# A change to a kernel

A Trainium2 kernel in raw Bass. Each change is traced through the code before it is run; then its result is given, and at the end why.

## The inputs

From the reference program:

~~~python
kernel_name = 'mk_gps_d2_gnn_r32_f13a30'
~~~

The reference program's inputs, by name, type and shape:

~~~text
x: float32 [3125, 256]
src: int32 [50000]
dst: int32 [50000]
edge_weight: float32 [50000]
L0_gnn_weight: float32 [256, 256]
L0_mix_W_qk: float32 [2, 256, 256]
L0_mix_b_qk: float32 [2, 256]
L0_mix_W_v: float32 [256, 256]
L0_mix_b_v: float32 [256]
L0_mix_gamma: float32 [256]
L0_mix_beta: float32 [256]
L0_ffn_router_w: float32 [32, 256]
L0_ffn_router_b: float32 [32]
L0_ffn_W1: float32 [32, 256, 64]
L0_ffn_b1: float32 [32, 64]
L0_ffn_W2: float32 [32, 64, 256]
L0_ffn_b2: float32 [32, 256]
L1_gnn_W_in: float32 [256, 256]
L1_gnn_b_in: float32 [256]
L1_gnn_W_agg: float32 [3, 256, 256]
L1_gnn_W_self: float32 [3, 256, 256]
L1_gnn_b_hid: float32 [3, 256]
L1_gnn_W_out: float32 [256, 256]
L1_gnn_b_out: float32 [256]
L1_mix_W_qkv: float32 [256, 768]
L1_mix_b_qkv: float32 [768]
L1_mix_W_out: float32 [256, 256]
L1_mix_b_out: float32 [256]
L1_ffn_Wr: float32 [256, 8]
L1_ffn_br: float32 [8]
L1_ffn_W1: float32 [8, 256, 512]
L1_ffn_b1: float32 [8, 512]
L1_ffn_W2: float32 [8, 512, 256]
L1_ffn_b2: float32 [8, 256]
L1_ffn_gamma: float32 [256]
L1_ffn_beta: float32 [256]
~~~

## The kernel

This version passes the check below. Parts that the changes do not touch are left out, as marked.

~~~python
from contextlib import ExitStack
import concourse.bass as bass
from concourse import mybir
F32 = mybir.dt.float32
BF16 = mybir.dt.bfloat16
I32 = mybir.dt.int32
U32 = mybir.dt.uint32
ALU = mybir.AluOpType
ACT = mybir.ActivationFunctionType
AX = mybir.AxisListType.X
P = 128
N, D, E = 3125, 256, 50000
KD = D // P
T = -(-N // P)
TAIL = N - (T - 1) * P
NP = T * P
EC = -(-E // P)
EREST = E - (EC - 1) * P
U = 32
NT = -(-((E + T * (P - 1)) // P) // U) * U
RING = 16
MRING = 8
SLOTS = 4
AHEAD = 4
AW = D + 1
EX, H0 = 32, 64
FT = -(-((N + EX * (P - 1)) // P) // 8) * 8
EX1, H1 = 8, 512
J1 = 2 * H1 // P
EPS = 1e-5
CAPACITY = float(-(-N * 5 // (4 * EX1)))
CH = [(c * 512, min(512, N - c * 512)) for c in range(-(-N // 512))]
CHP = [(c * 512, min(512, NP - c * 512)) for c in range(-(-NP // 512))]
TG = [(0, 8), (8, 8), (16, 6), (22, 3)]
def gps_kernel(nc, x, src, dst, edge_weight, gnn0_W, mix0_Wqk, mix0_bqk, mix0_Wv, mix0_bv, mix0_gamma,
# ... lines 36 to 38 left out
    records_d = nc.dram_tensor("records_d", [P, NT, 3], F32).ap()
    rows_d = nc.dram_tensor("rows_d", [NP, D], F32).ap()
    xs_d = nc.dram_tensor("xs_d", [FT * P, D], F32).ap()
    ys_d = nc.dram_tensor("ys_d", [FT * P, D], F32).ap()
    with ExitStack() as ctx:
        def sb(name, shape, dt=F32):
            return ctx.enter_context(nc.sbuf_tensor(name, shape, dt))
        sems = {}
        def sem(name):
            if name not in sems:
                sems[name] = ctx.enter_context(nc.semaphore(name))
            return sems[name]
        x_sb = sb("x_sb", [P, T, D])
        rows = sb("rows", [P, T, D])
        xT = sb("xT", [P, KD, NP])
        hT = sb("hT", [P, KD, NP])
        vals = sb("vals", [P, T, D])
# ... lines 56 to 73 left out
        ones = sb("ones", [P, P])
# ... lines 75 to 78 left out
        stats = sb("stats", [P, T, 6])
# ... lines 80 to 82 left out
        banks = [ctx.enter_context(nc.psum_tensor(f"bank{i}", [P, 512], F32)) for i in range(8)]
        def cols(a, n):
            return small[:, a:a + n]
# ... lines 86 to 88 left out
        kmax, ksum, kinv = cols(240, 2), cols(242, 2), cols(244, 2)
# ... lines 90 to 96 left out
        EP = EC + 1
# ... lines 98 to 101 left out
        EQ = EP // 4
# ... lines 103 to 140 left out
        WT = oh[:, :, :].rearrange("p a b -> p (a b)").rearrange("p (w k n) -> p w k n", w=2, k=KD)
# ... lines 142 to 153 left out
        def pt(ap):
            return ap.rearrange("(t p) d -> p t d", p=P)
        def kp(ap):
            return ap.rearrange("(k p) n -> p k n", p=P)
        def row(ap):
            return ap.rearrange("(a n) -> a n", a=1)
        def tw(t):
            return P if t < T - 1 else TAIL
        @block.sync
        def _(sp):
# ... lines 164 to 169 left out
            sp.wait_ge(sem("x_pad_set"), 1)
            sp.dma_start(x_sb[:, 0:T - 1, :], pt(x[0:(T - 1) * P, :])).then_inc(sem("x_loaded"), 16)
            sp.dma_start(x_sb[0:TAIL, T - 1, :], x[(T - 1) * P:N, :]).then_inc(sem("x_loaded"), 16)
            w = sem("w_block0")
            sp.dma_start(W0V[:, :, 0:D], kp(gnn0_W)).then_inc(w, 16)
            sp.dma_start(W0V[:, :, D:2 * D], kp(mix0_Wv)).then_inc(w, 16)
            sp.dma_start(Wk, kp(mix0_Wqk[1])).then_inc(w, 16)
            sp.dma_start(Wq, kp(mix0_Wqk[0])).then_inc(w, 16)
            sp.dma_start(colb[:, 0:2], mix0_bqk[1].rearrange("(k p) -> p k", p=P), allow_slow_non_contiguous=True).then_inc(w, 16)
            sp.dma_start(colb[:, 2:4], mix0_bqk[0].rearrange("(k p) -> p k", p=P), allow_slow_non_contiguous=True).then_inc(w, 16)
            sp.dma_start(colb[:, 4:6], mix0_gamma.rearrange("(k p) -> p k", p=P), allow_slow_non_contiguous=True).then_inc(w, 16)
            sp.dma_start(colb[:, 6:8], mix0_beta.rearrange("(k p) -> p k", p=P), allow_slow_non_contiguous=True).then_inc(w, 16)
            sp.dma_start(bcast[:, :], row(mix0_bv).to_broadcast([P, D])).then_inc(w, 16)
            sp.dma_start(rw, ffn0_rw).then_inc(w, 16)
            sp.dma_start(rowb[0:1, 0:EX], row(ffn0_rb)).then_inc(w, 16)
            for a, n in TG:
                sp.wait_ge(sem("rows_ready"), a + n)
                sp.dma_start(pt(rows_d)[:, a:a + n, :], rows[:, a:a + n, :]).then_inc(sem("rows_stored"), 16)
            sp.wait_ge(sem("sort_part0"), 16 * (8 * (EC // U) + EC % U))
            for q in (1, 2, 3):
                sp.wait_ge(sem(f"sort_part{q}"), 16 + 16 * 8 * (EC // U))
            sp.dma_start(recs[:, 0:NT, :], records_d).then_inc(sem("recs_loaded"), 16)
            sp.wait_ge(sem("acc_zero"), 1)
            xs_flat = xs_d.rearrange("(p a) d -> p (a d)", p=P)
# ... lines 194 to 200 left out
            def load_tile(n, s):
                e = sp.value_load(eidx[32:33, bass.ds(n, 1)], min_val=0, max_val=EX - 1)
                f = sem(f"f_loaded{s % 4}")
                sp.dma_start(f_w1[:, s % 4], ffn0_W1[bass.ds(e, 1)].rearrange("a (k p) n -> p (a k) n", p=P)).then_inc(f, 16)
                sp.dma_start(f_w2[:, s, :], ffn0_W2[bass.ds(e, 1)].rearrange("a p n -> (a p) n")).then_inc(f, 16)
# ... lines 206 to 221 left out
            for l in range(3):
# ... lines 223 to 228 left out
                for a, n in TG:
                    sp.wait_ge(sem("rows_ready"), (l + 1) * T + a + n)
                    sp.dma_start(pt(rows_d)[:, a:a + n, :], rows[:, a:a + n, :]).then_inc(sem("rows_stored"), 16)
            sp.wait_ge(sem("lin_taken"), 7 * T)
            sp.dma_start(top[:, 64:80].rearrange("p (k e) -> p k e", e=EX1), kp(ffn1_Wr)).then_inc(sem("wr_loaded"), 16)
            sp.dma_start(rowb[0:1, 512:520], row(ffn1_br)).then_inc(sem("wr_loaded"), 16)
# ... lines 235 to 238 left out
            for k in range(2):
# ... lines 240 to 243 left out
                sp.dma_start(colb[:, k * J1 // 2:(k + 1) * J1 // 2],
                             ffn1_b1[bass.ds(e, 1)].rearrange("a (j p) -> p (a j)", p=P),
                             allow_slow_non_contiguous=True).then_inc(w, 16)
                sp.dma_start(rowb[0:1, k * D:(k + 1) * D], ffn1_b2[bass.ds(e, 1)]).then_inc(w, 16)
            for c in range(9):
                sp.wait_ge(sem("out_ready"), c + 1)
                a, n = 3 * c, 3 if c < 8 else 0
                if n:
                    sp.dma_start(pt(out[a * P:(a + n) * P, :]), vals[:, a:a + n, :]).then_inc(sem("out_stored"), 16)
                else:
                    sp.dma_start(out[a * P:N, :], vals[0:TAIL, a, :]).then_inc(sem("out_stored"), 16)
            sp.wait_ge(sem("out_stored"), 16 * 9)
            sp.wait_ge(sem("rows_stored"), 16 * 4 * len(TG))
        @block.gpsimd
        def _(pool):
            c = sem("consts")
            nc.gpsimd.iota(iota[:, :], pattern=[[1, P]], base=0, channel_multiplier=0,
                           allow_small_or_imprecise_dtypes=True).then_inc(c, 1)
            pool.wait_ge(c, 1)
            nc.gpsimd.iota(iotaT, pattern=[[1, NT]], base=0, channel_multiplier=0,
                           allow_small_or_imprecise_dtypes=True).then_inc(c, 1)
            pool.wait_ge(c, 2)
            nc.gpsimd.iota(rowid[:, :], pattern=[[0, 1]], base=0, channel_multiplier=1,
                           allow_small_or_imprecise_dtypes=True).then_inc(c, 1)
            nc.gpsimd.memset(ones[:, :], 1.0).then_inc(c, 1)
            nc.gpsimd.memset(ident[:, :], 0.0).then_inc(c, 1)
            pool.wait_ge(c, 5)
            nc.gpsimd.affine_select(out=ident[:, :], in_=ident[:, :], compare_op=ALU.not_equal, fill=1.0, base=0,
                                    pattern=[[-1, P]], channel_multiplier=1).then_inc(c, 1)
            nc.gpsimd.affine_select(out=tri[:, :], in_=ones[:, :], compare_op=ALU.is_gt, fill=0.0, base=0,
                                    pattern=[[1, P]], channel_multiplier=-1).then_inc(c, 1)
            nc.gpsimd.tensor_scalar(rowok[:, :], rowid[:, :], float(TAIL), None, ALU.is_lt).then_inc(c, 1)
            copied = sem("sort_copied")
            def fill(h, j):
                nc.gpsimd.tensor_copy(idx[:, 8 * h:8 * h + 8], addr[:, bass.ds(j, 8)]).then_inc(copied, 1)
                nc.gpsimd.tensor_copy(srt[:, 8 * h:8 * h + 8, :], edge[:, bass.ds(j, 8), :]).then_inc(copied, 1)
            def scatter(u, rows_n, part):
                pool.indirect_dma_start(records_d.rearrange("p t c -> (p t) c"),
                                        bass.IndirectOffsetOnAxis(ap=idx[0:rows_n, u:u + 1], axis=0),
                                        srt[0:rows_n, u, :], None).then_inc(sem(f"sort_part{part}"), 16)
# ... lines 284 to 291 left out
            with pool.Fori(0, EC // U) as it:
                for q in range(4):
                    if q == 3:
                        pool.wait_ge(sem("edge_slots"), it + 2)
                    pool.wait_ge(sem(f"sort_part{(q + 1) % 4}"), it * 128 + (128 if q == 3 else 16))
                    fill((q + 1) % 4, it * U + 8 * q + 8)
                    pool.wait_ge(copied, it * 8 + (2 * q + 2))
# ... lines 299 to 304 left out
            def gathers(a):
                pool.wait_ge(sem("rows_stored"), 16 * len(TG) * (a + 1))
                with pool.Fori(0, NT // U) as it:
                    for q in range(U // 8):
                        pool.wait_ge(sem("gather_idx"), it * (U // 8) + (a * NT // 8 + q + 1))
                        for u in range(8 * q, 8 * q + 8):
                            if u % 4 == 0:
                                pool.wait_ge(sem("product"), it * U + (a * NT + u + 4 + U - RING))
                                pool.sem_inc(sem("turn"))
                            pool.indirect_dma_start(g[:, u % RING, 0:D], None, rows_d,
                                                    bass.IndirectOffsetOnAxis(ap=idx[:, u:u + 1], axis=0))\
                                .then_inc(sem(f"gathered{u % RING}"), 16)
                pool.wait_ge(sem("product"), U + (a + 1) * NT)
                pool.sem_inc(sem("agg_gathered"))
            gathers(0)
            pool.wait_ge(sem("zeros_stored"), 64)
            pool.wait_ge(sem("pos_ready"), 1)
            for t in range(T):
                pool.indirect_dma_start(xs_d, bass.IndirectOffsetOnAxis(ap=posI[0:tw(t), t:t + 1], axis=0),
                                        rows[0:tw(t), t, :], None).then_inc(sem("tokens_scattered"), 16)
            with pool.Fori(0, FT // 4) as it:
                for s in range(4):
                    pool.wait_ge(sem("f_y_ready"), it * 4 + (s + 3))
                    pool.sem_inc(sem("turn"))
                    pool.dma_start(ys_d[bass.ds((it * 4 + s) * P, P), :], f_y[:, s, :]).then_inc(sem(f"f_stored{s}"), 16)
            for s in range(4):
                pool.wait_ge(sem(f"f_stored{s}"), 16 * FT // 4)
            for t in range(T):
                pool.indirect_dma_start(vals[0:tw(t), t, :], None, ys_d,
                                        bass.IndirectOffsetOnAxis(ap=posI[0:tw(t), t:t + 1], axis=0))\
                    .then_inc(sem("tokens_back"), 16)
            for a in range(1, 4):
                gathers(a)
        @block.scalar
        def _(act):
            step = [0]
            def link(ins):
                step[0] += 1
                ins.then_inc(sem("act_step"), 1)
                act.wait_ge(sem("act_step"), step[0])
            def sqrt_of(k):
                act.wait_ge(sem("var_ready"), k + 1)
                nc.scalar.sqrt(ln[:, 1, :], ln[:, 0, :]).then_inc(sem("sqrt_ready"), 1)
            def take_transposed(s, dest, relu=False, rows_stage=None):
                for t in range(T + 2):
                    if t < T:
                        act.wait_ge(sem("tr_done"), s * T + t + 1)
                        nc.scalar.activation(dest[:, :, t * P:(t + 1) * P],
                                             banks[t % 2][:, 0:2 * P].rearrange("p (k n) -> p k n", k=KD),
                                             ACT.Relu if relu else ACT.Copy).then_inc(sem("tr_taken"), 1)
                    if rows_stage is not None and t >= 2:
                        act.wait_ge(sem("lin_done"), rows_stage * T + t - 1)
                        nc.scalar.copy(rows[:, t - 2, :], banks[4 + t % 2][:, 0:D]).then_inc(sem("lin_taken"), 1)
                        act.wait_ge(sem("lin_taken"), rows_stage * T + t - 1)
                        act.sem_inc(sem("rows_ready"), 1)
            def take_linearT(first, chunks, dest, bias):
                for e in range(KD):
                    for c, (a, n) in enumerate(chunks):
                        i = e * len(chunks) + c
                        act.wait_ge(sem("lt_done"), first + i + 1)
                        nc.scalar.activation(dest[:, e, a:a + n], banks[2 + i % 2][:, 0:n], ACT.Identity,
                                             bias=bias[:, e:e + 1]).then_inc(sem("lt_taken"), 1)
            def indices(a, it, parts):
                for q in parts:
                    act.wait_ge(sem("product"), it * U + (a * NT + 8 * q + 8))
                    nc.scalar.copy(idx[:, 8 * (q % 4):8 * (q % 4) + 8], recs[:, bass.ds(it * U + 8 * q, 8), 0])\
                        .then_inc(sem("gather_idx"), 1)
            def link_loop(ins, name, k, n, i):
                ins.then_inc(sem(name), 1)
                act.wait_ge(sem(name), k * n + (i + 1))
            def mix_first(k):
                act.wait_ge(sem("m_kv_done"), k + 1)
                nc.scalar.copy(s_x, xT[:, :, bass.ds(k * P, P)]).then_inc(sem("m_x"), 1)
                act.wait_ge(sem("m_proj"), k + 1)
                link_loop(nc.scalar.activation(s_junk, banks[2][:, 0:D], ACT.Copy, accum_out=m1[:, 0:1]), "m_link", k, 3, 0)
                link_loop(nc.scalar.mul(m1[:, 1:2], m1[:, 0:1], -1.0 / D), "m_link", k, 3, 1)
                nc.scalar.activation(s_k2, banks[2][:, 0:D], ACT.Square, bias=m1[:, 1:2],
                                     accum_out=m1[:, 2:3]).then_inc(sem("m_square"), 1)
                nc.scalar.copy(s_v, banks[2][:, D:2 * D])
                act.wait_ge(sem("m_scale"), k + 1)
                link_loop(nc.scalar.mul(s_k2, s_k2, m1[:, 4:5]), "m_link", k, 3, 2)
                nc.scalar.square(s_k4, s_k2).then_inc(sem("m_k4"), 1)
            def mix_second(k):
                act.wait_ge(sem("n_mixed"), k + 1)
                act.wait_ge(sem("n_scale"), k + 1)
                nc.scalar.copy(s_x, xT[:, :, bass.ds(k * P, P)]).then_inc(sem("n_x"), 1)
                act.wait_ge(sem("n_proj"), k + 1)
                link_loop(nc.scalar.activation(s_junk, banks[2][:, 0:D], ACT.Copy, accum_out=m1[:, 0:1]), "n_alink", k, 3, 0)
# ... lines 393 to 400 left out
            def self_rows(l, k):
                act.wait_ge(sem("self_taken"), k + (l * T + 1))
                nc.scalar.copy(s_h, hT[:, :, bass.ds(k * P, P)]).then_inc(sem("self_x"), 1)
            def beside(l, k):
                if l > 0:
                    self_rows(l, k)
                if l == 0:
                    mix_first(k)
                elif l == 1:
                    mix_second(k)
            def layer(l):
                last = NT // U - 1
                indices(l + 1, 0, (0, 1))
                with act.Fori(0, last) as it:
                    indices(l + 1, it, (2, 3))
                    beside(l, it * 2)
                    indices(l + 1, it, (4, 5))
                    beside(l, it * 2 + 1)
                indices(l + 1, last, (2, 3))
                beside(l, last * 2)
# ... lines 421 to 424 left out
            for k in range(KD):
                nc.scalar.activation(hT[:, k, 0:N], hT[:, k, 0:N], ACT.Exp, bias=kmax[:, k:k + 1],
                                     accum_out=ksum[:, k:k + 1]).then_inc(sem("exp_ready"), 1)
            for t in range(T):
                act.wait_ge(sem("et_done"), t + 1)
# ... lines 430 to 448 left out
            take_transposed(1, xT)
            act.wait_ge(sem("lin_taken"), 3 * T)
            w = sem("w_gnn1")
            act.dma_start(Wio[:, 0], kp(gnn1_Win)).then_inc(w, 16)
            act.dma_start(Wio[:, 1], kp(gnn1_Wout)).then_inc(w, 16)
            for l in range(3):
                act.dma_start(Was[:, l, :, 0:D], kp(gnn1_Wagg[l])).then_inc(w, 16)
                act.dma_start(Was[:, l, :, D:2 * D], kp(gnn1_Wself[l])).then_inc(w, 16)
            act.dma_start(colb[:, 8:10], gnn1_bin.rearrange("(k p) -> p k", p=P), allow_slow_non_contiguous=True).then_inc(w, 16)
            act.dma_start(colb[:, 10:12], mix1_bqkv[2 * D:3 * D].rearrange("(k p) -> p k", p=P), allow_slow_non_contiguous=True).then_inc(w, 16)
            def take_xT(n, b):
                act.wait_ge(sem("f_xt_done"), n + 1)
                act.wait_ge(sem("f_h_done"), n + 1)
                nc.scalar.copy(f_xT[:, b], banks[b][:, 0:2 * P].rearrange("p (k n) -> p k n", k=KD))\
                    .then_inc(sem("f_xt_taken"), 1)
            def take_h(n, b):
                act.wait_ge(sem("f_h_done"), n + 3)
                act.wait_ge(sem("f_o_done"), n + 1)
                nc.scalar.activation(f_h[:, b, :], banks[2 + b][0:H0, 0:P], ACT.Relu).then_inc(sem("f_h_taken"), 1)
            def load_x(n, s):
                act.dma_start(f_x[:, s, :], xs_d[bass.ds(n * P, P), :]).then_inc(sem(f"f_x_loaded{s}"), 16)
# ... lines 470 to 511 left out
            sqrt_of(3)
            take_transposed(6, xT)
            act.wait_ge(sem("rt_exp"), 1)
            nc.scalar.activation(top[0:1, 16:24], top[0:1, 8:16], ACT.Exp).then_inc(sem("rt_exp_done"), 1)
            act.wait_ge(sem("rt_exp"), 2)
            nc.scalar.activation(top[0:1, 16:24], top[0:1, 8:16], ACT.Exp).then_inc(sem("rt_exp_done"), 1)
            act.wait_ge(sem("rt_exp"), 3)
            nc.scalar.activation(top[0:1, 50:52], top[0:1, 48:50], ACT.Exp).then_inc(sem("rt_exp_done"), 1)
            act.wait_ge(sem("w_ffn1"), 160)
            i = 0
            for c in range(9):
                n = 384 if c < 8 else P
                for j in range(J1):
                    act.wait_ge(sem("h1_done"), i + 1)
                    if j == 0 and c >= 2:
                        act.wait_ge(sem("y1_done"), 3 * (c - 1))
                    nc.scalar.activation(gel[:, c % 2, j, 0:n], banks[i % 4][:, 0:n], ACT.Gelu,
                                         bias=colb[:, j:j + 1]).then_inc(sem("h1_taken"), 1)
                    i += 1
        @block.vector
        def _(dve):
            step = [0]
            V = nc.vector
            def link(ins):
                step[0] += 1
                ins.then_inc(sem("dve_step"), 1)
                dve.wait_ge(sem("dve_step"), step[0])
            def layer_norm(k, source, dest, ready, after=None):
                for t in range(T):
                    last = V.bn_stats(stats[:, t, :], source[:, t, :])
                link(last)
                for t in range(T):
                    last = V.bn_aggr(mv[:, t, :], stats[:, t, :])
                link(last)
                V.tensor_scalar(ln[:, 0, :], mv[:, :, 1], EPS, None, ALU.add).then_inc(sem("var_ready"), 1)
                dve.wait_ge(sem("sqrt_ready"), k + 1)
                link(V.reciprocal(ln[:, 2, :], ln[:, 1, :]))
                newton(ln[:, 2, :], ln[:, 0, :], ln[:, 3, :])
                for t in range(T + 4):
                    if t < T:
                        V.tensor_scalar(dest[:, t, :], source[:, t, :], mv[:, t, 0:1], ln[:, 2, t:t + 1],
                                        ALU.subtract, ALU.mult).then_inc(sem(ready), 1)
                    if after and t >= 4:
                        after(t - 4)
            def newton(r, v, tmp):
                link(V.tensor_tensor(tmp, r, r, ALU.mult))
                link(V.tensor_tensor(tmp, tmp, v, ALU.mult))
                link(V.tensor_scalar(tmp, tmp, -0.5, 1.5, ALU.mult, ALU.add))
                link(V.tensor_tensor(r, r, tmp, ALU.mult))
            V.memset(zero_row, 0.0).then_inc(sem("zero_row"), 1)
            V.memset(srcI[:, EC - 1:EC], T * P).then_inc(sem("edge_pad_set"), 1)
            V.memset(dstI[:, EC - 1:EC], 0).then_inc(sem("edge_pad_set"), 1)
            V.memset(wE[:, EC - 1:EC], 0.0).then_inc(sem("edge_pad_set"), 1)
            V.memset(x_sb[:, T - 1, :], 0.0).then_inc(sem("x_pad_set"), 1)
            link(V.memset(recs[:, :, :], 0.0))
            V.memset(recs[:, :, 1], -1.0).then_inc(sem("recs_empty"), 1)
# ... lines 568 to 582 left out
            def slots_of(nb, pre, total, k):
                dve.wait_ge(sem("bin_counts"), k + 1)
                link(V.tensor_scalar(cntI[:, 0:nb], total, float(P - 1), None, ALU.add))
                link(V.tensor_scalar(cntI[:, 0:nb], cntI[:, 0:nb], 7, None, ALU.logical_shift_right))
                link(V.tensor_copy(cnt[:, 0:nb], cntI[:, 0:nb]))
                link(V.tensor_tensor_scan(endt[:, 0:nb], ones[:, 0:nb], cnt[:, 0:nb], 0.0, ALU.mult, ALU.add))
                link(V.tensor_tensor(off[:, 0:nb], endt[:, 0:nb], cnt[:, 0:nb], ALU.subtract))
                link(V.tensor_scalar(off[:, 0:nb], off[:, 0:nb], float(P), -1.0, ALU.mult, ALU.add))
                link(V.tensor_tensor(off[:, 0:nb], off[:, 0:nb], pre, ALU.add))
# ... lines 592 to 617 left out
            for t in range(T):
                b = banks[4 + t % 2]
                dve.wait_ge(sem("lin_done"), t + 1)
                V.tensor_copy(rows[:, t, :], b[:, 0:D]).then_inc(sem("rows_ready"), 1)
                V.tensor_tensor(vals[:, t, :], b[:, D:2 * D], bcast[:, :], ALU.add).then_inc(sem("lin_taken"), 1)
            dve.wait_ge(sem("lin_taken"), T)
            dve.sem_inc(sem("v_bias_used"))
            dve.wait_ge(sem("lt_taken"), KD * len(CH))
            for k in range(KD):
                last = V.tensor_reduce(kmax[:, k:k + 1], hT[:, k, 0:N], AX, ALU.max, negate=True)
# ... lines 628 to 647 left out
            for t in range(T):
                dve.wait_ge(sem("lin_done"), T + t + 1)
                V.tensor_tensor(x_sb[:, t, :], x_sb[:, t, :], banks[4 + t % 2][:, 0:D], ALU.add)\
                    .then_inc(sem("lin_taken"), 1)
            def row_matrices(a, slot, tiles, done):
                m = oh[:, slot:slot + AHEAD, :]
                ins = V.tensor_tensor(m, iota[:, :].unsqueeze(1).to_broadcast([P, AHEAD, P]),
                                      recs[:, tiles, 1].unsqueeze(2).to_broadcast([P, AHEAD, P]), ALU.is_equal)
                if a == 0:
                    ins.then_inc(sem("matrix_01"), 1)
                    dve.wait_ge(sem("matrix_01"), done)
                    ins = V.tensor_tensor(m, m, recs[:, tiles, 2].unsqueeze(2).to_broadcast([P, AHEAD, P]), ALU.mult)
                ins.then_inc(sem("row_matrix"), 1)
            def sum_products(a, it, u):
                if u % AHEAD == 0:
                    row_matrices(a, (u + AHEAD) % MRING, bass.ds(it * U + (u + AHEAD), AHEAD),
                                 it * (U // AHEAD) + (u // AHEAD + 2))
                tile = dve.value_load(bins[:, bass.ds(it * U + u, 1)]).with_bounds(min_val=0, max_val=T)
                if u % 2 == 0:
                    dve.wait_ge(sem("product"), it * U + (a * NT + u + 2 + U))
                dve.wait_ge(sem("summed"), it * U + (a * NT + u + SLOTS))
                to = acc[:, bass.ds(tile, 1), :].rearrange("p a b -> p (a b)")
                V.tensor_tensor(to, to, banks[4 + u % SLOTS][:, 0:AW], ALU.add).then_inc(sem("summed"), 1)
            def start_sums(a):
                dve.wait_ge(sem("rows_stored"), 16 * len(TG) * (a + 1))
                V.memset(g[:, :, D:AW], 1.0).then_inc(sem("g_ones"), 1)
                row_matrices(a, 0, slice(0, AHEAD), 1)
            def take_self(k):
                dve.wait_ge(sem("self_done"), k[1])
                V.tensor_tensor(vals[:, bass.ds(k[0], 1), :].rearrange("p a b -> p (a b)"), banks[3][:, D:2 * D],
                                bcast[:, :], ALU.add).then_inc(sem("self_taken"), 1)
# ... lines 679 to 703 left out
            def link_loop(ins, name, k, n, i):
                ins.then_inc(sem(name), 1)
                dve.wait_ge(sem(name), k * n + (i + 1))
            def layer_sums(l):
                start_sums(l + 1)
                last = NT // U - 1
                with dve.Fori(0, last) as it:
                    for u in range(U):
                        beside(l, it * 2 + u // 16, u % 16)
                        sum_products(l + 1, it, u)
                for u in range(U):
                    if u < 16:
                        beside(l, last * 2, u)
                    sum_products(l + 1, last, u)
                dve.wait_ge(sem("summed"), (l + 2) * NT + SLOTS)
            dve.wait_ge(sem("recs_loaded"), 16)
            dve.wait_ge(sem("zeros_stored"), 64)
            start_sums(0)
            with dve.Fori(0, NT // U) as it:
                for u in range(U):
                    sum_products(0, it, u)
            dve.wait_ge(sem("summed"), NT + SLOTS)
            link(V.tensor_tensor(x_sb[:, :, :], x_sb[:, :, :], acc[:, 0:T, 0:D], ALU.add))
            dve.wait_ge(sem("rows_stored"), 16 * len(TG))
            def take_logits(t):
                dve.wait_ge(sem("lin_done"), 2 * T + t + 1)
                V.tensor_copy(r_lg[:, t, :], banks[4 + t % 2][:, 0:EX]).then_inc(sem("lin_taken"), 1)
            layer_norm(1, x_sb, rows, "normed", after=take_logits)
            dve.wait_ge(sem("lin_taken"), 3 * T)
            for t in range(T):
                last = V.max(out=r_m8[:, t, :], in_=r_lg[:, t, :])
# ... lines 735 to 741 left out
            link(V.tensor_scalar(r_oh[:, :, T - 1], r_oh[:, :, T - 1], rowok[:, :], None, ALU.mult))
            V.tensor_reduce(rowtot[:, 0:EX], r_oh, AX, ALU.add).then_inc(sem("edge_rowtot"), 1)
            link(V.memset(r_msk, 1.0))
            link(V.memset(r_msk[:, :, 0], 0.0))
# ... lines 746 to 771 left out
            def select(s, e):
                V.tensor_scalar(f_sel[:, s, :], f_row, e, None, ALU.is_equal).then_inc(sem("f_selected"), 1)
            def take_y(n, s, stored):
                dve.wait_ge(sem("f_o_done"), n + 3)
                if stored is not None:
                    dve.wait_ge(sem(f"f_stored{s}"), stored)
                V.tensor_scalar(f_y[:, s, :], banks[4 + s % 2][:, 0:D], 0.0, None, ALU.max)\
                    .then_inc(sem("f_y_ready"), 1)
            for s in range(4):
                select(s, f_exp[:, s:s + 1])
            dve.sem_inc(sem("f_y_ready"), 2)
            for n in range(4):
                take_y(n, n, None)
                select(n, f_exp[:, n + 4:n + 5])
            with dve.Fori(0, FT // 4 - 2) as it:
                for s in range(4):
                    take_y(it * 4 + (s + 4), s, it * 16 + 16)
                    select(s, f_exp[:, bass.ds(it * 4 + (s + 8), 1)])
            for n in range(FT - 4, FT):
                take_y(n, n % 4, 16 * (n // 4))
                if n + 4 < FT:
                    select(n % 4, f_exp[:, n + 4:n + 5])
            dve.wait_ge(sem("w_gnn1"), 10 * 16)
            for k in range(KD):
                V.tensor_scalar(b_in[:, k, :], ones[:, :], colb[:, 8 + k:9 + k], None, ALU.mult).then_inc(sem("b_in_ready"), 1)
            dve.wait_ge(sem("fold_done"), 4)
            V.tensor_copy(gbias, banks[6][:, 0:D]).then_inc(sem("gbias_ready"), 1)
            dve.wait_ge(sem("bhid_loaded"), 16)
            link(V.tensor_tensor(bcast[:, :], bcast[:, :], banks[6][:, D:2 * D], ALU.add))
            dve.sem_inc(sem("bhid_used"), 1)
            dve.wait_ge(sem("gbias_ready"), 1)
            dve.wait_ge(sem("tokens_back"), 16 * T)
            link(V.tensor_tensor(x_sb[:, 0:T - 1, :], x_sb[:, 0:T - 1, :], vals[:, 0:T - 1, :], ALU.add))
            link(V.tensor_tensor(x_sb[0:TAIL, T - 1, :], x_sb[0:TAIL, T - 1, :], vals[0:TAIL, T - 1, :], ALU.add))
            def rows_out(t):
                dve.wait_ge(sem("lin_done"), 3 * T + t + 1)
                V.tensor_tensor(rows[:, t, :], banks[4 + t % 2][:, 0:D], gbias, ALU.add).then_inc(sem("lin_taken"), 1)
                dve.wait_ge(sem("lin_taken"), 3 * T + t + 1)
                dve.sem_inc(sem("rows_ready"), 1)
            layer_norm(2, x_sb, rows, "normed", after=rows_out)
            dve.sem_inc(sem("self_taken"), 1)
            dve.wait_ge(sem("rows_ready"), 2 * T)
            for l in range(3):
                dve.wait_ge(sem("normed"), (3 + l) * T)
                link(V.memset(accF[:, :], 0.0))
                dve.wait_ge(sem("bhid_used"), 1) if l == 0 else dve.wait_ge(sem("bhid_loaded"), 16 * (l + 1))
                if l == 1:
                    dve.wait_ge(sem("kn_sqrt"), 1)
                    link(V.tensor_scalar(kn[:, 2:4], kn[:, 2:4], 1e-12, None, ALU.max))
                    link(V.reciprocal(kn[:, 0:2], kn[:, 2:4]))
                    link(V.tensor_scalar(kn[:, 0:2], kn[:, 0:2], float(N) ** -0.5, None, ALU.mult))
                    for k in range(KD):
                        V.tensor_scalar(kvs[:, k, :], kv[:, k, :], kn[:, k:k + 1], None, ALU.mult)\
                            .then_inc(sem("kv_scaled"), 1)
                layer_sums(l)
                if l == 0:
                    dve.wait_ge(sem("kv_closed"), 1)
                    for k in range(KD):
                        V.tensor_copy(kv[:, k, :], banks[k][:, 0:D]).then_inc(sem("kv_saved"), 1)
                        V.tensor_copy(kn[:, k:k + 1], banks[k][:, D:AW]).then_inc(sem("kv_saved"), 1)
                    dve.wait_ge(sem("kv_saved"), 2 * KD)
                    dve.sem_inc(sem("kn_ready"), 1)
                    link(V.tensor_scalar(invdeg, acc[:, 0:T, D], 1.0, None, ALU.max))
                    link(V.reciprocal(invdeg, invdeg))
                for t in range(T + 4):
                    if t < T:
                        V.scalar_tensor_tensor(rows[:, t, :], acc[:, t, 0:D], invdeg[:, t:t + 1], vals[:, t, :],
                                               ALU.mult, ALU.add).then_inc(sem("normed"), 1)
                    if l == 2 and t >= 4:
                        dve.wait_ge(sem("lin_done"), 6 * T + t - 3)
                        V.tensor_tensor(x_sb[:, t - 4, :], x_sb[:, t - 4, :], banks[4 + t % 2][:, 0:D], ALU.add)\
                            .then_inc(sem("lin_taken"), 1)
            dve.wait_ge(sem("lin_taken"), 7 * T)
            dve.wait_ge(sem("tr_done"), 6 * T)
            layer_norm(3, x_sb, rows, "normed")
            dve.wait_ge(sem("tr_taken"), 7 * T)
            for k in range(KD):
                link(V.tensor_reduce(kmax[:, k:k + 1], xT[:, k, 0:N], AX, ALU.add))
            V.tensor_scalar(ksum, kmax, 1.0 / N, None, ALU.mult).then_inc(sem("mean_ready"), 1)
            lg, e8, p8 = top[0:1, 0:8], top[0:1, 8:16], top[0:1, 16:24]
            s1, s2, s3, v8 = top[0:1, 24:25], top[0:1, 25:26], top[0:1, 32:40], top[0:1, 40:48]
            dve.wait_ge(sem("route_done"), 1)
            dve.wait_ge(sem("wr_loaded"), 32)
            link(V.tensor_tensor(lg, banks[7][0:1, 0:EX1], rowb[0:1, 512:520], ALU.add))
            def softmax8(k):
                link(V.tensor_reduce(s1, lg, AX, ALU.max))
                V.tensor_scalar(e8, lg, s1, None, ALU.subtract).then_inc(sem("rt_exp"), 1)
                dve.wait_ge(sem("rt_exp_done"), k)
                link(V.tensor_reduce(s1, p8, AX, ALU.add))
                link(V.reciprocal(s2, s1))
                link(V.tensor_scalar(p8, p8, s2, None, ALU.mult))
            softmax8(1)
            link(V.tensor_scalar(s3, p8, float(N), None, ALU.mult))
            link(V.tensor_scalar(v8, s3, CAPACITY, None, ALU.is_gt))
            link(V.reciprocal(s3, s3))
            link(V.tensor_scalar(s3, s3, CAPACITY, -1.0, ALU.mult, ALU.add))
            link(V.tensor_tensor(s3, s3, v8, ALU.mult))
            link(V.tensor_scalar(s3, s3, 1.0, None, ALU.add))
            link(V.tensor_tensor(lg, p8, s3, ALU.mult))
            softmax8(2)
            link(V.max(out=v8, in_=p8))
            link(V.max_index(out=eidx[0:1, 8:16].bitcast(U32), in_max=v8, in_values=p8))
            link(V.tensor_copy(top[0:1, 56:64], eidx[0:1, 8:16].bitcast(U32)))
# ... lines 875 to 890 left out
            for c in range(9):
# ... lines 892 to 916 left out
                link(V.tensor_tensor(v, v, wB[:, 0:D].unsqueeze(1).to_broadcast([P, b - a, D]), ALU.add))
                V.tensor_tensor(v, v, x_sb[:, a:b, :], ALU.add).then_inc(sem("out_ready"), 1)
        @block.tensor
        def _(pe):
            mm, tr = nc.tensor.matmul, nc.tensor.transpose
            def transpose(s, t):
                pe.wait_ge(sem("normed"), s * T + t + 1)
                if s * T + t >= 2:
                    pe.wait_ge(sem("tr_taken"), s * T + t - 1)
                for k in range(KD):
                    last = tr(banks[t % 2][:, k * P:(k + 1) * P], rows[:, t, k * P:(k + 1) * P], ident[:, :])
                last.then_inc(sem("tr_done"), 1)
            def transposes(s):
                for t in range(T):
                    transpose(s, t)
            def transposes_and_linear(s, s2, source, W, n, bias=None):
                for t in range(T + 2):
                    if t < T:
                        transpose(s, t)
                    if t >= 2:
                        pe.wait_ge(sem("tr_taken"), s * T + t - 1)
                        linear_tile(s2, t - 2, source, W, n, bias)
            def linear_tile(s, t, source, W, n, bias=None):
                pe.wait_ge(sem("lin_taken"), s * T + max(t - 1, 0)) if s or t >= 2 else None
                o = banks[4 + t % 2][:, 0:n]
                if bias is not None:
                    mm(o, ones[0:1, :], bias, start=True, stop=False)
                for k in range(KD):
                    last = mm(o, source[:, k, t * P:(t + 1) * P], W[:, k, 0:n],
                              start=k == 0 and bias is None, stop=k == KD - 1)
                last.then_inc(sem("lin_done"), 1)
            def linear(s, source, W, n, bias=None):
                for t in range(T):
                    linear_tile(s, t, source, W, n, bias)
            def linearT(first, chunks, W):
                for e in range(KD):
                    for c, (a, n) in enumerate(chunks):
                        i = e * len(chunks) + c
                        if first + i >= 2:
                            pe.wait_ge(sem("lt_taken"), first + i - 1)
                        for k in range(KD):
                            last = mm(banks[2 + i % 2][:, 0:n], W[:, k, e * P:(e + 1) * P], xT[:, k, a:a + n],
                                      start=k == 0, stop=k == KD - 1)
                        last.then_inc(sem("lt_done"), 1)
            def bin_counts(nb, k):
                pe.wait_ge(sem("edge_rowtot"), k + 1)
                mm(banks[7][:, 0:nb], tri[:, :], rowtot[:, 0:nb], start=True, stop=True)
                mm(banks[7][:, 32:32 + nb], ones[:, :], rowtot[:, 0:nb], start=True, stop=True)\
                    .then_inc(sem("bin_counts"), 1)
# ... lines 966 to 968 left out
            pe.wait_ge(sem("w_block0"), 11 * 16)
            pe.wait_ge(sem("tr_taken"), T)
            linear(0, xT, W0V, 2 * D)
            linearT(0, CH, Wk)
            pe.wait_ge(sem("exp_ready"), KD)
            pe.wait_ge(sem("lin_taken"), T)
            for t in range(T + 1):
                if t < T:
# ... lines 977 to 981 left out
                if t >= 1:
                    u = t - 1
                    pe.wait_ge(sem("et_taken"), u + 1)
                    for k in range(KD):
                        last = mm(banks[4 + k][:, 0:D], xt[0:tw(u), u % 2, k, :], vals[0:tw(u), u, :],
                                  start=u == 0, stop=u == T - 1)
                    last.then_inc(sem("lam_done"), 1)
            pe.wait_ge(sem("et_taken"), T)
            for k in range(KD):
                for j in range(KD):
                    last = tr(banks[k][:, j * P:(j + 1) * P], Wq[:, j, k * P:(k + 1) * P], ident[:, :])
                last.then_inc(sem("wqT_done"), 1)
            pe.wait_ge(sem("wqT_taken"), KD)
            pe.wait_ge(sem("bn_ready"), KD)
            pe.wait_ge(sem("lt_taken"), KD * len(CH))
            for j in range(KD):
                for k in range(KD):
                    last = mm(banks[2 + j][:, 0:D], WqT[:, k, j * P:(j + 1) * P], bn[:, k, :],
                              start=k == 0, stop=k == KD - 1)
                last.then_inc(sem("mx_done"), 1)
            for k in range(KD):
                last = mm(banks[6][0:1, 0:D], colb[:, 2 + k:3 + k], bn[:, k, :], start=k == 0, stop=k == KD - 1)
            last.then_inc(sem("mx_done"), 1)
            for k in range(KD):
                last = tr(banks[0][:, k * EX:(k + 1) * EX], rw[:, k * P:(k + 1) * P], ident[0:EX, 0:EX])
            last.then_inc(sem("rwT_done"), 1)
            pe.wait_ge(sem("mx_taken"), KD + 1)
            linear(1, xT, Mx, D, rowb[0:1, 256:512])
            def product(a, it, u):
                pe.wait_ge(sem(f"gathered{u % RING}"), it * (16 * U // RING) + (16 * (a * NT // RING + u // RING + 1)))
                if u % AHEAD == 0:
                    pe.wait_ge(sem("row_matrix"), it * (U // AHEAD) + (a * (NT // AHEAD + 1) + u // AHEAD + 1))
                pe.wait_ge(sem("summed"), it * U + (a * NT + u + 1))
                mm(banks[4 + u % SLOTS][:, 0:AW], oh[:, u % MRING, :], g[:, u % RING, :],
                   start=True, stop=True).then_inc(sem("product"), 1)
            pe.wait_ge(sem("lin_taken"), 2 * T)
            pe.sem_inc(sem("product"), U)
            pe.sem_inc(sem("summed"), SLOTS)
            pe.wait_ge(sem("g_ones"), 1)
            with pe.Fori(0, NT // U) as it:
                for u in range(U):
                    product(0, it, u)
            pe.wait_ge(sem("rwT_taken"), 1)
            transposes_and_linear(1, 2, xT, rwT, EX, rowb[0:1, 0:EX])
            bin_counts(EX, 1)
            pe.sem_inc(sem("f_h_done"), 2)
            pe.sem_inc(sem("f_o_done"), 2)
            pe.wait_ge(sem("lin_taken"), 3 * T)
            def f_transpose(s, loaded):
                pe.wait_ge(sem(f"f_x_loaded{s}"), loaded)
                for k in range(KD):
                    last = tr(banks[s % 2][:, k * P:(k + 1) * P], f_x[:, s, k * P:(k + 1) * P], ident[:, :])
                last.then_inc(sem("f_xt_done"), 1)
            def f_hidden(n, s, loaded):
                pe.wait_ge(sem(f"f_loaded{s % 4}"), loaded)
                pe.wait_ge(sem("f_xt_taken"), n + 1)
                pe.wait_ge(sem("f_selected"), n + 1)
                o = banks[2 + s % 2][0:H0, 0:P]
                mm(o, f_b1, f_sel[:, s % 4, :], start=True, stop=False)
                for k in range(KD):
                    last = mm(o, f_w1[:, s % 4, k, :], f_xT[:, s % 2, k, :], start=False, stop=k == KD - 1)
                last.then_inc(sem("f_h_done"), 1)
            def f_out(n, s):
                pe.wait_ge(sem("f_h_taken"), n + 1)
                pe.wait_ge(sem("f_y_ready"), n + 1)
                o = banks[4 + s % 2][:, 0:D]
                mm(o, f_sel[:, s % 4, :], f_b2, start=True, stop=False)
                mm(o, f_h[:, s % 2, :], f_w2[:, s, :], start=False, stop=True).then_inc(sem("f_o_done"), 1)
            pe.wait_ge(sem("f_parts"), 1)
            f_transpose(0, 16)
# ... lines 1052 to 1137 left out
            def layer_products(l):
                pe.wait_ge(sem("g_ones"), l + 2)
                last = NT // U - 1
                with pe.Fori(0, last) as it:
                    for u in range(U):
                        beside(l, it * 2 + u // 16, u % 16, P)
                        product(l + 1, it, u)
                for u in range(U):
                    if u < 16:
                        beside(l, last * 2, u, TAIL)
                    product(l + 1, last, u)
            pe.wait_ge(sem("zero_row"), 1)
            pe.wait_ge(sem("tr_taken"), 3 * T)
            for c in range(KD):
                mm(banks[c][:, 0:AW], ones[64:65, :], zero_row, start=True, stop=False)
# ... lines 1153 to 1155 left out
            pe.sem_inc(sem("n_mixed_taken"), 1)
            pe.wait_ge(sem("lin_taken"), 4 * T)
            for l in range(3):
                if l == 1:
                    pe.wait_ge(sem("kv_scaled"), KD)
                    for j in range(KD):
                        for k in range(KD):
                            last = tr(banks[j][:, k * P:(k + 1) * P], kvs[:, k, j * P:(j + 1) * P], ident[:, :])
                    last.then_inc(sem("kvT_done"), 1)
                    pe.wait_ge(sem("kvT_taken"), KD)
                    for c in range(KD):
                        for j in range(KD):
                            last = mm(banks[2 + c][:, 0:D], kvT[:, j, c * P:(c + 1) * P], Wo1[:, j, :],
                                      start=j == 0, stop=j == KD - 1)
                    last.then_inc(sem("m2_done"), 1)
                    pe.wait_ge(sem("m2_taken"), KD)
                layer_products(l)
                if l == 0:
                    for c in range(KD):
                        last = mm(banks[c][:, 0:AW], ones[64:65, :], zero_row, start=False, stop=True)
                    last.then_inc(sem("kv_closed"), 1)
                    pe.wait_ge(sem("kv_saved"), 2 * KD)
                if l < 2:
                    transposes_and_linear(3 + l, 4 + l, hT, Was[:, l + 1], D)
                    pe.wait_ge(sem("lin_taken"), (5 + l) * T)
                else:
                    transposes_and_linear(5, 6, hT, Wio[:, 1], D, rowb[0:1, 768:1024])
            transposes(6)
            pe.wait_ge(sem("mean_ready"), 1)
            pe.wait_ge(sem("wr_loaded"), 32)
            for k in range(KD):
                last = mm(banks[7][0:1, 0:EX1], ksum[:, k:k + 1], top[:, 64 + 8 * k:72 + 8 * k], start=k == 0, stop=k == KD - 1)
            last.then_inc(sem("route_done"), 1)
            pe.wait_ge(sem("gates_ready"), 1)
            mm(banks[7][:, 16:18], ones[0:1, :], top[0:1, 52:54], start=True, stop=True).then_inc(sem("gates_spread"), 1)
            pe.wait_ge(sem("w_ffn1"), 160)
            pe.wait_ge(sem("lin_taken"), 7 * T)
            i = 0
            for c in range(9):
                n = 384 if c < 8 else P
                for j in range(J1):
                    if i >= 4:
                        pe.wait_ge(sem("h1_taken"), i - 3)
                    for k in range(KD):
                        last = mm(banks[i % 4][:, 0:n], W1c[:, j * 2 // J1, k, (j % (J1 // 2)) * P:(j % (J1 // 2) + 1) * P],
                                  xT[:, k, c * 384:c * 384 + n], start=k == 0, stop=k == KD - 1)
                    last.then_inc(sem("h1_done"), 1)
                    i += 1
                pe.wait_ge(sem("h1_taken"), i)
                pe.wait_ge(sem("w2_scaled"), J1)
                for s in range(n // P):
                    t = 3 * c + s
                    if t >= 2:
                        pe.wait_ge(sem("y1_taken"), t - 1)
                    o = banks[4 + t % 2][:, 0:D]
                    mm(o, ones[0:1, :], rowb[0:1, 0:D], start=True, stop=False)
                    for j in range(J1):
                        last = mm(o, gel[:, c % 2, j, s * P:(s + 1) * P], W2c[:, j, :], start=False, stop=j == J1 - 1)
                    last.then_inc(sem("y1_done"), 1)
_INS = ['x', 'src', 'dst', 'edge_weight', 'L0_gnn_weight', 'L0_mix_W_qk', 'L0_mix_b_qk', 'L0_mix_W_v', 'L0_mix_b_v',
# ... lines 1216 to 1219 left out
def kernel(**inputs):
# ... lines 1221 to 1226 left out
    for name in _INS:
        a = _np.ascontiguousarray(inputs[name])
        arrays[f"in_{name}"] = a
        args.append(nc.dram_tensor(f"in_{name}", a.shape, _mybir.dt.from_np(a.dtype), kind="ExternalInput").ap())
    args.append(nc.dram_tensor("out_0", (N, D), F32, kind="ExternalOutput").ap())
# ... lines 1232 to 1235 left out
~~~

## The check

Each version is built for the chip and then run in the instruction-level simulator with its race detector on. The run must end, and the outputs must be finite and agree with the reference within bounds. A version can fail by a data race, a semaphore race, a deadlock, NaN or inf, wrong values, a read of memory that it has not written, or a refusal by the build. The simulator fills memory that was never written with NaN and refuses most reads of bytes that still belong to an earlier tile.

## Change 1, to the kernel above

~~~diff
--- before.py
+++ after.py
@@ -332,7 +332,7 @@
             for t in range(T):
                 pool.indirect_dma_start(vals[0:tw(t), t, :], None, ys_d,
                                         bass.IndirectOffsetOnAxis(ap=posI[0:tw(t), t:t + 1], axis=0))\
-                    .then_inc(sem("tokens_back"), 16)
+                    .then_inc(sem(f"gathered{t % RING}"), 16)
             for a in range(1, 4):
                 gathers(a)
         @block.scalar
@@ -536,10 +536,11 @@
                 step[0] += 1
                 ins.then_inc(sem("dve_step"), 1)
                 dve.wait_ge(sem("dve_step"), step[0])
-            def layer_norm(k, source, dest, ready, after=None):
-                for t in range(T):
-                    last = V.bn_stats(stats[:, t, :], source[:, t, :])
-                link(last)
+            def layer_norm(k, source, dest, ready, after=None, have_stats=False):
+                if not have_stats:
+                    for t in range(T):
+                        last = V.bn_stats(stats[:, t, :], source[:, t, :])
+                    link(last)
                 for t in range(T):
                     last = V.bn_aggr(mv[:, t, :], stats[:, t, :])
                 link(last)
@@ -800,15 +801,21 @@
             link(V.tensor_tensor(bcast[:, :], bcast[:, :], banks[6][:, D:2 * D], ALU.add))
             dve.sem_inc(sem("bhid_used"), 1)
             dve.wait_ge(sem("gbias_ready"), 1)
-            dve.wait_ge(sem("tokens_back"), 16 * T)
-            link(V.tensor_tensor(x_sb[:, 0:T - 1, :], x_sb[:, 0:T - 1, :], vals[:, 0:T - 1, :], ALU.add))
-            link(V.tensor_tensor(x_sb[0:TAIL, T - 1, :], x_sb[0:TAIL, T - 1, :], vals[0:TAIL, T - 1, :], ALU.add))
+            for t in range(T + 1):
+                if t < T:
+                    dve.wait_ge(sem(f"gathered{t % RING}"), 16 * (NT // RING + t // RING + 1))
+                    xt_ = x_sb[0:tw(t), t, :]
+                    V.tensor_tensor(xt_, xt_, vals[0:tw(t), t, :], ALU.add).then_inc(sem("x_added"), 1)
+                if t >= 1:
+                    dve.wait_ge(sem("x_added"), t)
+                    last = V.bn_stats(stats[:, t - 1, :], x_sb[:, t - 1, :])
+            link(last)
             def rows_out(t):
                 dve.wait_ge(sem("lin_done"), 3 * T + t + 1)
                 V.tensor_tensor(rows[:, t, :], banks[4 + t % 2][:, 0:D], gbias, ALU.add).then_inc(sem("lin_taken"), 1)
                 dve.wait_ge(sem("lin_taken"), 3 * T + t + 1)
                 dve.sem_inc(sem("rows_ready"), 1)
-            layer_norm(2, x_sb, rows, "normed", after=rows_out)
+            layer_norm(2, x_sb, rows, "normed", after=rows_out, have_stats=True)
             dve.sem_inc(sem("self_taken"), 1)
             dve.wait_ge(sem("rows_ready"), 2 * T)
             for l in range(3):
@@ -833,21 +840,24 @@
                     dve.sem_inc(sem("kn_ready"), 1)
                     link(V.tensor_scalar(invdeg, acc[:, 0:T, D], 1.0, None, ALU.max))
                     link(V.reciprocal(invdeg, invdeg))
-                for t in range(T + 4):
+                for t in range(T + 5):
                     if t < T:
                         V.scalar_tensor_tensor(rows[:, t, :], acc[:, t, 0:D], invdeg[:, t:t + 1], vals[:, t, :],
                                                ALU.mult, ALU.add).then_inc(sem("normed"), 1)
-                    if l == 2 and t >= 4:
+                    if l == 2 and 4 <= t < T + 4:
                         dve.wait_ge(sem("lin_done"), 6 * T + t - 3)
                         V.tensor_tensor(x_sb[:, t - 4, :], x_sb[:, t - 4, :], banks[4 + t % 2][:, 0:D], ALU.add)\
                             .then_inc(sem("lin_taken"), 1)
+                    if l == 2 and t >= 5:
+                        dve.wait_ge(sem("lin_taken"), 6 * T + t - 4)
+                        last = V.bn_stats(stats[:, t - 5, :], x_sb[:, t - 5, :])
+            link(last)
             dve.wait_ge(sem("lin_taken"), 7 * T)
             dve.wait_ge(sem("tr_done"), 6 * T)
-            layer_norm(3, x_sb, rows, "normed")
-            dve.wait_ge(sem("tr_taken"), 7 * T)
-            for k in range(KD):
-                link(V.tensor_reduce(kmax[:, k:k + 1], xT[:, k, 0:N], AX, ALU.add))
-            V.tensor_scalar(ksum, kmax, 1.0 / N, None, ALU.mult).then_inc(sem("mean_ready"), 1)
+            layer_norm(3, x_sb, rows, "normed", have_stats=True)
+            dve.wait_ge(sem("col_sums"), 1)
+            for k in range(KD):
+                V.tensor_scalar(ksum[:, k:k + 1], banks[6 + k][:, 0:1], 1.0 / N, None, ALU.mult).then_inc(sem("mean_ready"), 1)
             lg, e8, p8 = top[0:1, 0:8], top[0:1, 8:16], top[0:1, 16:24]
             s1, s2, s3, v8 = top[0:1, 24:25], top[0:1, 25:26], top[0:1, 32:40], top[0:1, 40:48]
             dve.wait_ge(sem("route_done"), 1)
@@ -1008,7 +1018,9 @@
             pe.wait_ge(sem("mx_taken"), KD + 1)
             linear(1, xT, Mx, D, rowb[0:1, 256:512])
             def product(a, it, u):
-                pe.wait_ge(sem(f"gathered{u % RING}"), it * (16 * U // RING) + (16 * (a * NT // RING + u // RING + 1)))
+                tokens = 0 if a == 0 else len(range(u % RING, T, RING))
+                pe.wait_ge(sem(f"gathered{u % RING}"),
+                           it * (16 * U // RING) + (16 * (a * NT // RING + u // RING + 1 + tokens)))
                 if u % AHEAD == 0:
                     pe.wait_ge(sem("row_matrix"), it * (U // AHEAD) + (a * (NT // AHEAD + 1) + u // AHEAD + 1))
                 pe.wait_ge(sem("summed"), it * U + (a * NT + u + 1))
@@ -1180,8 +1192,13 @@
                     pe.wait_ge(sem("lin_taken"), (5 + l) * T)
                 else:
                     transposes_and_linear(5, 6, hT, Wio[:, 1], D, rowb[0:1, 768:1024])
-            transposes(6)
-            pe.wait_ge(sem("mean_ready"), 1)
+            for t in range(T):
+                transpose(6, t)
+                for k in range(KD):
+                    last = mm(banks[6 + k][:, 0:1], rows[0:tw(t), t, k * P:(k + 1) * P], ones[0:tw(t), 0:1],
+                              start=t == 0, stop=t == T - 1)
+            last.then_inc(sem("col_sums"), 1)
+            pe.wait_ge(sem("mean_ready"), KD)
             pe.wait_ge(sem("wr_loaded"), 32)
             for k in range(KD):
                 last = mm(banks[7][0:1, 0:EX1], ksum[:, k:k + 1], top[:, 64 + 8 * k:72 + 8 * k], start=k == 0, stop=k == KD - 1)
~~~

### Trace

1. Hunks in order.
 - Pool: the 25 token gathers into `vals` increment `gathered{t % RING}` instead of `tokens_back`.
 - `layer_norm`: a `have_stats` flag skips `bn_stats` and its link.
 - DVE, before layer norm 2: the two large adds become 25 per-tile adds on `x_sb`, with new semaphore `x_added`, and `bn_stats` one tile behind.
 - DVE, last layer: the loop runs to T + 5, with `bn_stats` one tile behind the `x_sb` add.
 - DVE, mean: the reduce of `xT` and the wait `tr_taken` 7T go; `banks[6]` and `banks[7]` column 0 are scaled into `ksum`; `mean_ready` now gets 2.
 - PE `product`: the `gathered` target gains `tokens`.
 - PE, end: column-sum matmuls beside the transposes, new semaphore `col_sums`, wait `mean_ready` 2.

2. Constants: N = 3125, so T = 25 and TAIL = 53. 53175 // 128 = 415, rounded up to 32s gives NT = 416. NT // RING = 26, so `gathers(0)` leaves each `gathered{r}` at 26·16 = 416.

3. Are the product targets right? Tokens t = 0..24 give rings 0..8 two gathers and rings 9..15 one. `len(range(u % RING, T, RING))` gives 2 for u % 16 ≤ 8 and 1 above. For a = 1, it = 0, u = 0 the target is 16·(26 + 0 + 1 + 2) = 464: 416 + 32 + 16. For u = 25 (ring 9): 16·(26 + 1 + 1 + 1) = 464 = 416 + 16 + 32. For a = 3, it = 12, u = 31 (ring 15): 384 + 16·(78 + 1 + 1 + 1) = 1680; actual 4·416 + 16 = 1680. The arithmetic holds.

4. Can a token increment meet a product wait of a = 0? `gathers(0)` ends with `pool.wait_ge(sem("product"), U + (a + 1) * NT)`, so all 416 products have passed their waits before any token gather is issued. Can `gathers(1)` overlap token gathers? It first waits `rows_stored` 128, which needs rows from layer norm 2, after DVE has waited on every ring's last token. Both close.

5. Next the DVE waits: `dve.wait_ge(sem(f"gathered{t % RING}"), 16 * (NT // RING + t // RING + 1))`. For t = 0 that is `gathered0` ≥ 432; for t = 16 it is 448. For t = 8: `gathered8` ≥ 432; for t = 24: 448. For t = 9..15 there is one gather per ring, 432.

6. Are the two token gathers of ring 0 ordered? Pool's loop is `for t in range(T): pool.indirect_dma_start(vals[0:tw(t), t, :], ...)`, with no wait inside. Gather 16 is issued while gather 0 may be in flight, both adding to `gathered0` from 416. Nothing makes gather 16 depend on DVE's wait for 432. The Trainium skill's page "DMA: Bandwidth & Descriptors" says the 16 engines finish independently, each posting +1, and that two DMAs in flight on one semaphore can let a wait for the first pass on the second's early increments. A concrete schedule: 15 engines post for gather 0, one of them also posts for gather 16, the sum is 416 + 16 = 432, and a share of `vals[:, 0, :]` has not landed. The Pool queue's issue order does not order these two gathers' increments.

7. Did the earlier use avoid this? In `gathers`, slot u % 16 is refilled only after `product` has passed the earlier use: target u + 4 + 32 − 16 before the group starting at u, so the products through u + 3 − 16 are done, each having waited for its gather. One gather per ring semaphore is in flight there. The old token wait was 16·T for all 25 together, which no partial set can meet. The new 432 waits for t = 0..8 have neither protection. That is a finding: different increments can meet the same wait.

8. Per-tile adds: add t increments `x_added`; `bn_stats` of t − 1 waits for t. At t = 1 it waits 1, at t = 25 it waits 25; both sides are on in-order DVE. The last tile adds partitions 0..52 and `bn_stats` reads 128; the pad was set by `V.memset(x_sb[:, T - 1, :], 0.0)` and later full-tile adds. `link(last)` takes the final `bn_stats` before `bn_aggr`.

9. Last layer: at t = 5 `lin_taken` ≥ 6T + 1 covers tile 0; at t = 29 it is 6T + 25 and covers tile 24. The add stops at t = 28, reading `banks[4]` for tile 24, matching PE's 24 % 2. `link(last)` sits outside the l loop, once, on the bn_stats of tile 24. Sound.

10. Column sums: lhsT `rows[0:tw, t, 128 columns]` and rhs `ones[0:tw, 0:1]` give [128, 1], one fp32 column, with tail K = 53, so pad rows stay out. Two accumulation groups are interleaved; does one `start` clear the other's bits? They sit in different banks, 6 and 7, and the transposes write 0 and 1. Earlier DVE reads of banks 6 and 7 (`sum_products`) precede the `normed` increments that PE waits on. `rows` are written before `normed`, and nothing printed rewrites them.

11. Bank 7 is rewritten by the route matmul after `mean_ready` ≥ 2, which follows both DVE reads. `ksum` is then complete.

12. What did the removed `tr_taken` 7T cover? PE's `transpose(6, 24)` waits only 6T + 23, while h1 matmul 0 overwrites `banks[0]` and reads `xT`. ACT runs `take_transposed(6, xT)` before its three Exps; DVE waits `rt_exp_done` in `softmax8`, and PE waits `gates_ready`. Its increment is on a left-out line, but the gates matmul consumes the result of the third Exp. The printed chain orders the copies, given ACT's FIFO, so no fault is shown here.

13. Weighing: every count matches and the mean path looks ordered. The unordered pair on `gathered0` .. `gathered8` exists on every run as a structure, although stale data would appear only on some timings. The detector is expected to meet the ambiguous wait at t = 0 first, as a semaphore race rather than wrong values; the remaining chance is that it treats gathers of one Pool queue as completing in order.

Verdict before the run: it fails with a semaphore race (chance of passing: 24 in 100).

### Result

The version failed with a semaphore race.

~~~text
SemaphoreRace: DVE (I-4682) waits for semaphore $139 gathered0 >= 432, which can be met by Pool (I-1078) (incremented it to 432) and also by Pool (I-1126) (incremented it to 448): on hardware the wait may pass after either.
~~~

## Trying a fix

Step 6 found this: I-1078 is token gather 0, I-1126 is gather 16, and DVE's 432 on `gathered0` is the wait at t = 0. The repair holds gathers 16 to 24 behind their ring's earlier gather; a Pool wait does so for all nine rings.

~~~diff
--- before.py
+++ after.py
@@ -331,4 +331,6 @@
                 pool.wait_ge(sem(f"f_stored{s}"), 16 * FT // 4)
             for t in range(T):
+                if t >= RING:
+                    pool.wait_ge(sem(f"gathered{t % RING}"), 16 * (NT // RING + t // RING))
                 pool.indirect_dma_start(vals[0:tw(t), t, :], None, ys_d,
                                         bass.IndirectOffsetOnAxis(ap=posI[0:tw(t), t:t + 1], axis=0))\
~~~

For t = 16 to 24 Pool waits for 432 on its own ring, so the increments toward 448 follow those that DVE's 432 counts. Gathers 0 to 8 complete without DVE, so no cycle arises, and no count changes. The remaining risk lies in faults hidden until now: the column sums in banks 6 and 7, the dropped `tr_taken` wait, or left-out users of `mean_ready`. Their printed ordering looks complete, so a pass is likely. Chance of passing: 83 in 100.

The patched version passed the check.

The pass confirms that holding gathers 16 to 24 behind their ring's first gather ends the race, and shows no second fault; the patched version was not run on a chip. The patch cures the fault. It gives up the overlap of gathers t and t + 16. DVE could instead wait for 448 at t = 0 to 8, at the price of later adds. No run tested the column sums or the dropped `tr_taken` wait alone.

## Why change 1 failed

The rule is in the message and in the Trainium skill's page "DMA: Bandwidth & Descriptors": engines finish independently, so a wait for the first of two DMAs in flight on one semaphore can pass early. The page reports stale partitions from this in one test program on trn2, so a chip could be harmed too. Before the change, `dve.wait_ge(sem("tokens_back"), 16 * T)` waited for the total of all 25 gathers.

The trace in hindsight. Step 6 decided it, and step 7 rightly contrasted the slot reuse guarded by `product`. The open doubt in step 13, whether the detector would treat one Pool queue's gathers as completing in order, is settled by the message: it does not. The targets of step 3 recount to 464, 464 and 1680, and the repair leaves them unchanged. Step 12 rested partly on the left-out increment of `gates_ready`. Its statement that the gates matmul consumes the third Exp's result is not shown by the printed lines: that Exp writes `top[0:1, 50:52]`, the matmul reads `top[0:1, 52:54]`, and what links them is left out. The pass of the patched version reports no fault in the column sums or in the removed `tr_taken` wait; that says nothing more about a chip.

To carry over. When one total-count DMA wait is split into waits on a ring of semaphores, check that each wait either counts every DMA that may be in flight on its semaphore, or that the next DMA on that semaphore is ordered after the wait or after the full count of the earlier ones; issue order on one queue does not give this.
